# A change to a kernel

A Trainium2 kernel in raw Bass. Each change is traced through the code before it is run; then its result is given, and at the end why.

## The inputs

From the reference program:

~~~python
kernel_name = 'mk_adaln_d1_jaxref_r4_f8030c'
_drawn_inputs = setup_inputs
def setup_inputs(seed: int=0):
    np.random.seed(seed)
    _w = jnp.asarray
    def _L0_attn_setup():
        import jax, jax.numpy as jnp
        import numpy as np
        BATCH, SEQ, D_MODEL, D_STATE = (4, 1024, 512, 256)
        key = jax.random.key(seed)
        kx, kb, kc = jax.random.split(key, 3)
        x = jax.random.normal(kx, (BATCH, SEQ, D_MODEL), dtype=jnp.float32)
        B = jax.random.normal(kb, (D_STATE, D_MODEL), dtype=jnp.float32) * 0.01
        C = jax.random.normal(kc, (D_MODEL, D_STATE), dtype=jnp.float32) * 0.01
        D = jnp.zeros((D_MODEL,), dtype=jnp.float32)
        return {'x': x, 'B': B, 'C': C, 'D': D}
    _L0_attn_in = _L0_attn_setup()
    def _L0_ffn_setup():
        import jax, jax.numpy as jnp
        import numpy as np
        E = 8
        K = 2
        DIM = 512
        INTER = 352
        N_SHARED = 2
        STD = 0.02
        key = jax.random.key(seed)
        ks = jax.random.split(key, 9)
        B, S = (2, 512)
        return {'x': jax.random.normal(ks[0], (B, S, DIM), dtype=jnp.float32), 'gate_w': jax.random.normal(ks[1], (E, DIM), dtype=jnp.float32) * STD, 'router_bias': jnp.zeros((E,), dtype=jnp.float32), 'W1': jax.random.normal(ks[2], (E, DIM, INTER), dtype=jnp.float32) * STD, 'W3': jax.random.normal(ks[3], (E, DIM, INTER), dtype=jnp.float32) * STD, 'W2': jax.random.normal(ks[4], (E, INTER, DIM), dtype=jnp.float32) * STD, 'sw1': jax.random.normal(ks[5], (N_SHARED * INTER, DIM), dtype=jnp.float32) * STD, 'sw3': jax.random.normal(ks[6], (N_SHARED * INTER, DIM), dtype=jnp.float32) * STD, 'sw2': jax.random.normal(ks[7], (DIM, N_SHARED * INTER), dtype=jnp.float32) * STD}
    _L0_ffn_in = _L0_ffn_setup()
    _L0_c = _w((lambda *s: np.random.randn(*s).astype(np.float32) * 0.05)(1, 512))
    _L0_wmod = _w((lambda *s: np.random.randn(*s).astype(np.float32) * 0.05)(512, 6 * 512) * 512 ** (-0.5))
    _d = {'L0_attn_x': _L0_attn_in['x'], 'L0_attn_B': _L0_attn_in['B'], 'L0_attn_C': _L0_attn_in['C'], 'L0_attn_D': _L0_attn_in['D'], 'L0_ffn_gate_w': _L0_ffn_in['gate_w'], 'L0_ffn_router_bias': _L0_ffn_in['router_bias'], 'L0_ffn_W1': _L0_ffn_in['W1'], 'L0_ffn_W3': _L0_ffn_in['W3'], 'L0_ffn_W2': _L0_ffn_in['W2'], 'L0_ffn_sw1': _L0_ffn_in['sw1'], 'L0_ffn_sw3': _L0_ffn_in['sw3'], 'L0_ffn_sw2': _L0_ffn_in['sw2'], 'L0_c': _L0_c, 'L0_wmod': _L0_wmod}
    _x0 = _d['L0_attn_x']
    _d['L0_attn_x'] = jax.random.normal(jax.random.fold_in(jax.random.key(seed), 1), (1, 2048, 512), dtype=_x0.dtype)
    del _x0
    return _d
def setup_inputs(seed=0):
    import zlib
    import numpy as np
    out = dict(_drawn_inputs(seed))
    spreads = {'L0_attn_D': (0.0, 0.325), 'L0_ffn_router_bias': (0.0, 0.8)}
    factors = {'L0_attn_B': 6.532,
     'L0_attn_C': 6.521,
     'L0_ffn_gate_w': 8.0,
     'L0_ffn_W1': 7.96,
     'L0_ffn_W3': 7.806,
     'L0_ffn_W2': 7.794,
     'L0_ffn_sw1': 3.999,
     'L0_ffn_sw3': 3.911,
     'L0_ffn_sw2': 3.904}
    for name, (base, spread) in spreads.items():
        noise = np.random.default_rng([zlib.crc32(name.encode()), seed]).standard_normal(out[name].shape)
        drawn = base * np.exp(spread * noise) if base else spread * noise
        out[name] = jnp.asarray(drawn.astype(out[name].dtype))
    for name, factor in factors.items():
        out[name] = (out[name] * factor).astype(out[name].dtype)
    return out
~~~

## The kernel

This version passes the check below. Parts that the changes do not touch are left out, as marked.

~~~python
from contextlib import ExitStack
import concourse.bass as bass
from concourse import mybir
F32 = mybir.dt.float32
F32R = mybir.dt.float32r
BF16 = mybir.dt.bfloat16
I32 = mybir.dt.int32
U32 = mybir.dt.uint32
ALU = mybir.AluOpType
ACT = mybir.ActivationFunctionType
AX = mybir.AxisListType
P = 128
T, D, N, F, E = 2048, 512, 256, 352, 8
KD, KN = D // P, N // P
NT = T // P
NP = NT // 2
KF = -(-F // P)
FP = KF * P
UP = 2 * F
WSZ = KD * UP + KF * D
WDN = KD * UP
PIECES = [(0, WDN // 2), (WDN // 2, WDN), (WDN, WSZ)]
# ... lines 23 to 30 left out
BIG = 3.0e38
# ... lines 32 to 48 left out
def build(nc, x, ccol, wmod, bt, ct, dvec, gwt, rb, w_all, consts, out):
# ... lines 50 to 52 left out
    with ExitStack() as ctx:
        def sb(name, shape, dt=F32):
            return ctx.enter_context(nc.sbuf_tensor(name, shape, dt))
        def sem(name):
            return ctx.enter_context(nc.semaphore(name))
        bank = [ctx.enter_context(nc.psum_tensor(f"bank{i}", [P, 512], F32)) for i in range(8)]
# ... lines 59 to 61 left out
        ident = const("ident")
        tri_b = sb("tri_b", [P, P], BF16)
        ones_b = sb("ones_b", [P, P], BF16)
        x_all = sb("x_all", [P, NT, D])
        whi = sb("whi", [P, 2 * WSZ], F32R)
        wlo = sb("wlo", [P, 2 * WSZ], F32R)
        raw = sb("raw", [P, WSZ])
        mods = sb("mods", [P, 6, D])
        a12 = sb("a12", [P, 2, D])
        bhi = sb("bhi", [P, KD, N], F32R)
        blo = sb("blo", [P, KD, N], F32R)
        chi = sb("chi", [P, KN, D], F32R)
        clo = sb("clo", [P, KN, D], F32R)
        gw = sb("gw", [P, KD, E])
        rbias = sb("rbias", [P, E])
        cols = sb("cols", [P, 2, KD])
        bsa = sb("bsa", [P, KN])
# ... lines 79 to 83 left out
        tbuf = sb("tbuf", [P, 2, D])
        tmpa = sb("tmpa", [P, 2, D])
        h2 = sb("h2", [P, 2, D])
        thi = sb("thi", [P, KD, 2 * P], F32R)
        tlo = sb("tlo", [P, KD, 2 * P], F32R)
        st = sb("st", [P, KN, 2 * P])
        shi = sb("shi", [P, KN, 2 * P], F32R)
        slo = sb("slo", [P, KN, 2 * P], F32R)
        xtf = sb("xtf", [P, 2, D])
        bn1 = sb("bn1", [P, 2, 6])
        bn2 = sb("bn2", [P, 2, 6])
        mv1 = sb("mv1", [P, 2, 2])
# ... lines 96 to 98 left out
        rs1 = sb("rs1", [P, 2])
# ... lines 100 to 129 left out
        xbl = tlo[:, :, :].rearrange("p a b -> p (a b)").rearrange("p (b d) -> p b d", b=2)
# ... lines 131 to 134 left out
        xin = h2
        ybuf = tmpa
# ... lines 137 to 151 stand in the diff
        s_silb = sem("s_silb")
        s_mod = sem("s_mod")
        s_modc = sem("s_modc")
        s_colT = sem("s_colT")
        s_cols = sem("s_cols")
# ... lines 157 to 163 stand in the diff
        chain = sem("chain")
        pchain = sem("pchain")
        s_bn1, s_st1, s_rs1, s_ve1 = sem("s_bn1"), sem("s_st1"), sem("s_rs1"), sem("s_ve1")
        s_bn2, s_st2, s_rs2, s_ve2 = sem("s_bn2"), sem("s_st2"), sem("s_rs2"), sem("s_ve2")
        s_t = sem("s_t")
        s_tT = sem("s_tT")
        s_thi = sem("s_thi")
        s_tlo = sem("s_tlo")
        s_stp = sem("s_stp")
        s_tanh = sem("s_tanh")
        s_shi = sem("s_shi")
        s_slo = sem("s_slo")
        s_xa, s_xb, s_xd = sem("s_xa"), sem("s_xb"), sem("s_xd")
        s_at = sem("s_at")
        s_x1 = sem("s_x1")
# ... lines 179 to 194 left out
        for sec in "ASC":
            for n in ("xt", "xhi", "xlo", "up", "silu", "g", "gt", "ghi", "glo", "dn", "y", "idx"):
                q[sec, n] = sem(f"{n}_{sec}")
            q[sec, "xin"] = [sem(f"xin{j}_{sec}") for j in range(2)]
            q[sec, "ydma"] = [sem(f"ydma{j}_{sec}") for j in range(2)]
        s_gath = [sem(f"s_gath{j}") for j in range(2)]
# ... lines 201 to 206 stand in the diff
            with eng.Fori(5, NP) as it:
                body(it, 5, NP - 1)
            for it in range(NP, NP + 4):
                body(it, it, it)
# ... lines 211 to 222 left out
        def live(lag, lo, hi):
            return lo - lag >= 0 and hi - lag < NP
# ... lines 225 to 244 left out
        @block.sync
        def _(sp):
# ... lines 247 to 272 stand in the diff
            sp.dma_start(ys[SMIN * P:, :].rearrange("(s p) d -> p s d", p=P),
                         zrow[:, :].unsqueeze(1).to_broadcast([P, SMAX - SMIN, D])).then_inc(s_pad, 16)
            sp.dma_start(xs[E * R:, :], zrow[:, :]).then_inc(s_pad, 16)
            sp.wait_ge(s_mod, 6)
            for g in range(2, 4):
                tiles(g)
            def body(it, lo, hi):
                if live(3, lo, hi):
                    p = it - 3
                    left = value(sp, p * 64)
                    sp.wait_ge(s_nat, p * 16 + 16)
                    if is_last(lo):
                        sp.wait_ge(s_xd, NP)
                    elif lo > 3:
                        sp.wait_ge(s_scat, left)
                    sp.dma_start(hrow[is_last(lo)], hs[bass.ds(p * 2 * P, 2 * P), :].rearrange("(b p) d -> p b d", p=P)
                                 ).then_inc(s_hrow[is_last(lo)], 16)
                if live(2, lo, hi):
                    p = it - 2
                    sp.wait_ge(s_h2, p * 2 + 2)
                    sp.dma_start(hs[bass.ds(p * 2 * P, 2 * P), :].rearrange("(b p) d -> p b d", p=P),
                                 h2[:, :, :]).then_inc(s_nat, 16)
# ... lines 295 to 355 left out
        def _(pool):
# ... lines 357 to 376 left out
            def with_d(it, lo, hi):
                if live(1, lo, hi):
                    p = it - 1
                    pool.wait_ge(s_t, p * 2 + 2)
                    if lo > 1:
                        pool.wait_ge(s_xd, p)
                    for j in range(2):
                        pool.tensor_tensor(tmpa[:, j, :], tbuf[:, j, :], a12[:, 0, :], ALU.mult).then_inc(s_xa, 1)
                    pool.wait_ge(s_xa, p * 2 + 2)
                    for j in range(2):
                        pool.tensor_tensor(tmpa[:, j, :], tmpa[:, j, :], a12[:, 1, :], ALU.add).then_inc(s_xb, 1)
                    pool.wait_ge(s_xb, p * 2 + 2)
# ... lines 389 to 395 stand in the diff
                    pool.wait_ge(s_st2, p * 2 + 2)
                    pool.tensor_tensor(ve2[:, :], mv2[:, :, 1], eps_t[:, :], ALU.add).then_inc(s_ve2, 1)
                    pool.wait_ge(s_ve2, p + 1)
                    if lo > 2:
                        pool.wait_ge(s_h2, p * 2)
                    pool.tensor_tensor(rs2[:, :], ve2[:, :], mhalf[:, :], ALU.pow).then_inc(s_rs2, 1)
                if live(0, lo, hi):
                    pool.wait_ge(s_st1, it * 2 + 2)
                    pool.tensor_tensor(ve1[:, :], mv1[:, :, 1], eps_t[:, :], ALU.add).then_inc(s_ve1, 1)
                    pool.wait_ge(s_ve1, it + 1)
# ... lines 406 to 412 stand in the diff
                    fetch(0, WSZ, lambda: None)
                def scatter():
                    p = it - 3
                    landed, known = value(pool, p * 16 + 16), value(pool, p * KR + KR)
                    pool.wait_ge(s_fold, 1)
                    pool.wait_ge(s_hrow[is_last(lo)], 16 if is_last(lo) else landed)
                    pool.wait_ge(s_rt, known)
                    for j in range(2):
                        for k in range(2):
                            pool.indirect_dma_start(
                                xs[:, :], bass.IndirectOffsetOnAxis(ap=idx4[is_last(lo)][:, 2 * j + k:2 * j + k + 1],
                                                              axis=0),
                                hrow[is_last(lo)][:, j, :], None).then_inc(s_scat, 16)
                if live(3, lo, hi) and is_last(lo):
                    scatter()
                if live(3, lo, hi) and not is_last(lo):
                    scatter()
# ... lines 430 to 446 stand in the diff
            down_a = raw[:, WDN:WSZ].rearrange("p (m d) -> p m d", d=D)
            pool.tensor_tensor(down_a, down_a, mods[:, 5, :].unsqueeze(1).to_broadcast([P, KF, D]),
                               ALU.mult).then_inc(s_w2g, 1)
            iterations(pool, body, 3)
            def table(at, low_, high_):
                return pool.value_load(ti[0:1, bass.ds(at, 1)], min_val=low_, max_val=high_)
# ... lines 453 to 457 left out
            fetch(table(TB_ORDER + 1, 0, E), 0, lambda: pool.wait_ge(q["A", "dn"], NT))
# ... lines 459 to 487 left out
        def _(act):
            def hidden(p, j, lo):
                n = p * 2 + (j + 1)
                act.wait_ge(q["A", "up"], n)
                if lo > 3 or j:
                    act.wait_ge(q["A", "g"], p * 2 + j)
                act.activation(s1[:, :], bank[2][:, 0:F], ACT.Silu).then_inc(q["A", "silu"], 1)
                act.wait_ge(q["A", "gt"], n)
                if lo > 3 or j:
                    act.wait_ge(q["A", "dn"], p * 2 + j)
                act.activation(gth[:, :], bank[4 + j][:, 0:FP], ACT.Copy).then_inc(q["A", "ghi"], 1)
            def first_weights(k):
                a, b = PIECES[k]
                act.wait_ge(l_w0[k], 16)
# ... lines 502 to 520 stand in the diff
                    if lo > 3:
                        act.wait_ge(q["A", "up"], p * 2)
                        act.wait_ge(s_gate, p)
                    else:
                        act.wait_ge(s_gb, 1)
                    for j in range(2):
                        act.activation(xah[:, j, :], bank[4 + j][:, :], ACT.Copy).then_inc(q["A", "xhi"], 1)
                        act.activation(xtf[:, j, :], bank[4 + j][:, :], ACT.Copy).then_inc(s_xtf, 1)
                    act.wait_ge(s_gate, p + 1)
                    act.activation(sc[:, bass.ds(p * 2, 2), :],
                                   bank[7][:, 0:2 * E].rearrange("p (b e) -> p b e", b=2),
                                   ACT.Sigmoid).then_inc(s_sc, 1)
                    if lo == 3:
# ... lines 534 to 553 stand in the diff
                    hidden(it - 3, 1, lo)
            act.wait_ge(l_small, 32)
            act.activation(sil[:, :], c_in[:, :], ACT.Silu).then_inc(s_sil, 1)
# ... lines 557 to 571 stand in the diff
                act.activation(xbh[:, j, :], bank[j][:, :], ACT.Copy).then_inc(q["S", "xhi"], 1)
            def result(i, j, first):
# ... lines 574 to 576 left out
                act.activation(ybuf[:, j, :], bank[5 + j][:, :], ACT.Copy).then_inc(q["S", "y"], 1)
# ... lines 578 to 593 left out
            act.wait_ge(s_stp, NP)
# ... lines 595 to 599 left out
        def _(pe):
            def product(dst, pairs):
                n = len(pairs)
                for m, (ah, al, bh, bl) in enumerate(pairs):
                    pe.matmul(dst, ah, bh, start=(m == 0), stop=False)
                    pe.matmul(dst, ah, bl, start=False, stop=False)
# ... lines 606 to 634 stand in the diff
                return mm
            def up(sec, i, j, off, there=None):
                xh, xl = (xah, xal) if sec == "A" else (xbh, xbl)
                pe.wait_ge(q[sec, "xlo"], i * 2 + (j + 1))
                for m in range(KD):
                    a = slice(m * P, (m + 1) * P)
                    if there and m % (KD // 2) == 0:
                        pe.wait_ge(w_ready, there[m // (KD // 2)])
                    for h in range(2):
# ... lines 644 to 648 left out
                        mm = pe.matmul(dst, xl[:, j, a], wh, start=False, stop=(m == KD - 1))
                mm.then_inc(q[sec, "up"], 1)
            def down(sec, i, j, off, to, there=None):
# ... lines 652 to 654 left out
                for m in range(KF):
                    a = slice(m * P, (m + 1) * P)
                    w = off + (WDN + m * D)
                    wh, wl = whi[:, bass.ds(w, D)], wlo[:, bass.ds(w, D)]
# ... lines 659 to 661 left out
                    mm = pe.matmul(dst, gtl[:, a], wh, start=False, stop=(m == KF - 1))
                mm.then_inc(q[sec, "dn"], 1)
            def turn_g(dst):
# ... lines 665 to 703 stand in the diff
                    down("A", it - 4, 1, 0, 0)
                if is_last(lo):
                    last_tile()
                if live(3, lo, hi):
# ... lines 708 to 712 left out
                    for j in range(2):
                        for k in range(KD):
                            mm = pe.matmul(bank[7][:, j * E:(j + 1) * E], xtf[:, j, k * P:(k + 1) * P],
# ... lines 716 to 739 left out
                if live(3, lo, hi):
                    pe.wait_ge(s_xtf, (it - 3) * 2 + 2)
# ... lines 742 to 757 stand in the diff
                        ranks()
                if live(3, lo, hi):
                    p = it - 3
                    if lo > 3:
                        pe.wait_ge(q["A", "y"], (it - 4) * 2 + 1)
                    if lo == hi == 3:
                        pe.wait_ge(w_ready, NW)
# ... lines 765 to 779 stand in the diff
                transposes(bank[j], xin[:, j, :]).then_inc(q["S", "xt"], 1)
            off_b = [pe.alloc_register(f"off_b{j}") for j in range(2)]
            need_up = [pe.alloc_register(f"need_up{k}") for k in range(2)]
            need_dn = [pe.alloc_register(f"need_dn{j}") for j in range(2)]
            def look_up(n, j):
                pe.reg_mov(off_b[j], pe.value_load(ti[0:1, bass.ds(n + TB_OFF, 1)], min_val=0, max_val=WSZ))
                need = pe.value_load(ti[0:1, bass.ds(n + TB_NEED, 1)], min_val=NW, max_val=NW * (E + 1))
# ... lines 787 to 826 left out
        def _(dve):
            count = [0]
            def link(ins, wait=True):
                count[0] += 1
                ins.then_inc(chain, 1)
                if wait:
                    dve.wait_ge(chain, count[0])
            dve.wait_ge(l_small, 32)
            link(dve.tensor_copy(tri_b[:, :], const("tri")))
            link(dve.tensor_copy(ones_b[:, :], const("ones")))
# ... lines 837 to 848 stand in the diff
                dve.wait_ge(q["A", "silu"], n)
                if lo > 3 or j:
                    dve.wait_ge(q["A", "gt"], p * 2 + j)
                dve.tensor_tensor(gbuf[:, 0:F], s1[:, :], bank[3][:, 0:F], ALU.mult).then_inc(q["A", "g"], 1)
            def low_a(p, j, lo):
                dve.wait_ge(q["A", "ghi"], p * 2 + (j + 1))
                dve.tensor_tensor(gtl[:, :], bank[4 + j][:, 0:FP], gth[:, :].bitcast(F32),
                                  ALU.subtract).then_inc(q["A", "glo"], 1)
            def finish_a(p, j, lo):
                dve.wait_ge(q["A", "dn"], p * 2 + (j + 1))
                xt = x_all[:, bass.ds(p * 2 + j, 1), :].rearrange("p a d -> p (a d)")
                dve.tensor_tensor(xt, bank[j][:, :], xt, ALU.add).then_inc(q["A", "y"], 1)
            def route(it, lo, hi, *which):
# ... lines 862 to 867 left out
                for n in which:
                    if n == 0:
                        dve.wait_ge(s_sc, p + 1)
                        ins = dve.tensor_tensor(sel[:, :, :], sc[:, pair, :],
# ... lines 872 to 874 left out
                    if n in (1, 7):
                        ins = dve.tensor_reduce(rm[:, :], sel[:, :, :], AX.X, ALU.max)
                    if n in (2, 8):
                        ins = dve.tensor_tensor(ra[:, :, :], sel[:, :, :], of_both(rm), ALU.is_equal)
                    if n in (3, 9):
                        ins = dve.scalar_tensor_tensor(rc[:, :, :], ra[:, :, :], -float(E), io8, ALU.mult, ALU.add)
                    if n in (4, 10):
                        ins = dve.tensor_reduce(ri[:, :], rc[:, :, :], AX.X, ALU.min)
                    if n in (5, 11):
                        ins = dve.tensor_tensor(oh[n // 11][:, pair, :], io, of_both(ri), ALU.is_equal)
                    if n == 6:
                        ins = dve.scalar_tensor_tensor(sel[:, :, :], oh[0][:, pair, :], -BIG, sel[:, :, :],
                                                       ALU.mult, ALU.add)
                    if n == 12:
                        ins = dve.tensor_tensor(mask[:, :, :], oh[0][:, pair, :], oh[1][:, pair, :], ALU.add)
                    if n == 13:
                        dve.wait_ge(s_rank, p + 1)
                        ins = dve.tensor_tensor(rc[:, :, :], bank[7][:, 2 * E:4 * E].rearrange("p (t e) -> p t e", e=E),
                                                rbase[:, :].unsqueeze(1).to_broadcast([P, 2, E]), ALU.add)
                    if n == 14:
                        ins = dve.tensor_tensor(rbase[:, :], bank[7][:, 4 * E:5 * E], rbase[:, :], ALU.add)
# ... lines 896 to 906 left out
            S, J = SMAX, E + 2
# ... lines 908 to 919 left out
            done, used = (state[r0, S * E + n * J * E:S * E + (n + 1) * J * E].rearrange("o (s e) -> o s e", e=E)
# ... lines 921 to 943 left out
            def table_rest():
# ... lines 945 to 958 left out
                link(dve.tensor_reduce(tr[:, 1:1 + J], done, AX.X, ALU.add), False)
                link(dve.tensor_reduce(tr[:, 1 + J:1 + 2 * J], used, AX.X, ALU.add))
# ... lines 961 to 963 left out
            def first_weights(k):
                a, b = PIECES[k]
# ... lines 966 to 984 stand in the diff
                        dve.wait_ge(s_xtf, p * 2 + (j + 1))
                        dve.tensor_tensor(xal[:, j, :], bank[4 + j][:, :], xah[:, j, :].bitcast(F32),
                                          ALU.subtract).then_inc(q["A", "xlo"], 1)
                if live(2, lo, hi):
                    p = it - 2
                    dve.wait_ge(s_at, p + 1)
                    dve.wait_ge(s_xd, p + 1)
                    for j in range(2):
                        xt = x_all[:, bass.ds(p * 2 + j, 1), :].rearrange("p a d -> p (a d)")
# ... lines 994 to 1000 stand in the diff
                if live(2, lo, hi):
                    p = it - 2
                    done = value(dve, p * 2 + 2)
                    dve.wait_ge(l_small, 32)
                    dve.wait_ge(s_x1, done)
                    for j in range(2):
                        xt = x_all[:, bass.ds(p * 2 + j, 1), :].rearrange("p a d -> p (a d)")
                        dve.bn_stats(bn2[:, j, :], xt).then_inc(s_bn2, 1)
                if live(0, lo, hi):
                    done = value(dve, it * 2 + 2)
                    dve.wait_ge(l_small, 32)
# ... lines 1012 to 1017 stand in the diff
                    dve.wait_ge(s_bn2, done)
# ... lines 1019 to 1022 left out
                between(0)
                if live(3, lo, hi):
                    product_a(it - 3, 0, lo)
                between(1)
                if live(2, lo, hi):
                    p = it - 2
                    dve.wait_ge(s_st2, p * 2 + 2)
# ... lines 1030 to 1035 stand in the diff
                                                 ALU.subtract, ALU.mult).then_inc(s_u, 1)
                        between(2 + j)
                else:
                    between(2, 3)
                if live(4, lo, hi):
                    finish_a(it - 4, 1, lo)
# ... lines 1042 to 1047 stand in the diff
                        dve.scalar_tensor_tensor(h2[:, j, :], h2[:, j, :], rs2[:, j:j + 1], mods[:, 3, :],
                                                 ALU.mult, ALU.add).then_inc(s_h2, 1)
                        between(5 + j)
                else:
                    between(5, 6)
                if live(3, lo, hi) and not is_last(lo):
# ... lines 1054 to 1078 stand in the diff
                    table_rows()
                if lo == 3:
                    first_weights(2)
                if live(3, lo, hi):
                    product_a(it - 3, 1, lo)
                between(13, 14, 15)
                if live(3, lo, hi):
                    finish_a(it - 3, 0, lo)
                between(16)
                if live(3, lo, hi):
                    low_a(it - 3, 1, lo)
                between(17, 18, 19)
                if is_last(lo):
                    table_rest()
# ... lines 1093 to 1125 stand in the diff
            for g in range(2, 4):
                dve.wait_ge(l_x[g], 16)
            body(4, 4, 4)
            with dve.Fori(5, NP) as it:
                body(it, 5, NP - 1)
# ... lines 1131 to 1159 left out
            def finish(i, c, j):
                dve.wait_ge(q["S", "dn"], i * 2 + (j + 1))
                xt = x_all[:, bass.ds(c * 2 + j, 1), :].rearrange("p a d -> p (a d)")
# ... lines 1163 to 1187 left out
                dve.tensor_tensor(gbuf[:, 0:F], s1[:, :], bank[3][:, 0:F], ALU.mult).then_inc(q["S", "g"], 1)
# ... lines 1189 to 1262 left out
~~~

## The check

Each version is built for the chip and then run in the instruction-level simulator with its race detector on. The run must end, and the outputs must be finite and agree with the reference within bounds. A version can fail by a data race, a semaphore race, a deadlock, NaN or inf, wrong values, a read of memory that it has not written, or a refusal by the build. The simulator fills memory that was never written with NaN and refuses most reads of bytes that still belong to an earlier tile.

## Change 1, to the kernel above

~~~diff
--- before.py
+++ after.py
@@ -137,15 +137,16 @@
         hrow = [mods[:, 0:2, :], tmpa[:, :, :]]
         btr = xtf[:, :, :].rearrange("p b d -> p (b d)").rearrange("p (k n) -> p k n", k=KD)
         cga = h2
-        dbc = st[:, :, :].rearrange("p k n -> p (k n)")
+        dbc = a12[:, 1, :]
         silb = [gbuf[:, k * P:(k + 1) * P] for k in range(KF)] + [big3[:, 0:P]]
-        ring = [x_all[:, NT // 2 + r * KD:NT // 2 + (r + 1) * KD, :] for r in range(2)] + [
-            raw[:, r * KD * D:(r + 1) * KD * D].rearrange("p (k n) -> p k n", k=KD) for r in range(2)]
+        ring = [x_all[:, r:r + KD, :] for r in (NT // 2, NT // 2 + KD, KD)]
         l_small = sem("l_small")
         l_gate = sem("l_gate")
+        l_bt = sem("l_bt")
         l_attn = sem("l_attn")
         l_x = [sem(f"l_x{g}") for g in range(4)]
-        l_wm = [sem(f"l_wm{j}") for j in range(4)]
+        l_x23 = sem("l_x23")
+        l_wm = [sem(f"l_wm{j}") for j in range(3)]
         l_w0 = [sem(f"l_w0{k}") for k in range(NW)]
         s_w0 = sem("s_w0")
         s_sil = sem("s_sil")
@@ -157,7 +158,10 @@
         s_bsaT = sem("s_bsaT")
         s_ga, s_gb = sem("s_ga"), sem("s_gb")
         s_cga = sem("s_cga")
-        s_bhi = sem("s_bhi")
+        s_bhi, s_blo = sem("s_bhi"), sem("s_blo")
+        s_chi = sem("s_chi")
+        s_abs = sem("s_abs")
+        s_xu = sem("s_xu")
         s_fold = sem("s_fold")
         s_foldc = sem("s_foldc")
         s_a12 = sem("s_a12")
@@ -201,6 +205,7 @@
         s_c2, s_c3, s_c4 = sem("s_c2"), sem("s_c3"), sem("s_c4")
         block = ctx.enter_context(nc.Block())
         WM = [1, 0, 2, 4, 3, 5]
+        SLOT, LOADED, MBANK = [0, 1, 2, 0, 1, 0], [16, 16, 16, 32, 32, 48], [0, 1, 0, 1, 7, 4]
         def iterations(eng, body, first=0):
             for it in range(first, 5):
                 body(it, it, it)
@@ -247,26 +252,32 @@
             wm_v = wmod.rearrange("(k p) (j n) -> j p k n", p=P, j=6)
             x_v = x.rearrange("(g b p) d -> g p b d", b=4, p=P)
             def piece(i):
-                if i >= 4:
-                    sp.wait_ge(s_mod, i - 3)
-                sp.dma_start(ring[i % 4], wm_v[WM[i]]).then_inc(l_wm[i % 4], 16)
+                if i >= 3:
+                    sp.wait_ge(s_mod, [1, 2, 4][i - 3])
+                sp.dma_start(ring[SLOT[i]], wm_v[WM[i]]).then_inc(l_wm[SLOT[i]], 16)
             def tiles(g):
                 sp.dma_start(x_all[:, 4 * g:4 * g + 4, :], x_v[g]).then_inc(l_x[g], 16)
             sp.dma_start(c_in[:, :], ccol).then_inc(l_small, 16)
             sp.dma_start(cst[:, :], consts).then_inc(l_small, 16)
             piece(0)
+            sp.dma_start(x_all[:, 0:2, :], x_v[0][:, 0:2, :]).then_inc(l_x[0], 16)
             piece(1)
-            tiles(0)
+            sp.dma_start(x_all[:, 2:4, :], x_v[0][:, 2:4, :]).then_inc(l_x23, 16)
+            sp.dma_start(btr, bt).then_inc(l_bt, 16)
             piece(2)
-            sp.dma_start(btr, bt).then_inc(l_attn, 16)
+            sp.dma_start(cga[:, :, :], ct).then_inc(l_attn, 16)
             sp.dma_start(dbc, dvec.to_broadcast([P, D])).then_inc(l_attn, 16)
-            sp.dma_start(cga[:, :, :], ct).then_inc(l_attn, 16)
-            for i in range(3, 6):
-                piece(i)
-            sp.wait_ge(s_mod, 4)
-            for k, (a, b) in enumerate(PIECES):
+            piece(3)
+            def shared(k):
+                a, b = PIECES[k]
                 sp.dma_start(raw[:, a:b], w_all[SHARED_A * P:(SHARED_A + 1) * P, a:b]).then_inc(l_w0[k], 16)
+            shared(0)
+            shared(1)
+            piece(4)
+            sp.wait_ge(s_mod, 3)
             tiles(1)
+            piece(5)
+            shared(2)
             sp.dma_start(gw[:, :, :], gwt).then_inc(l_gate, 16)
             sp.dma_start(rbias[:, :], rb.to_broadcast([P, E])).then_inc(l_gate, 16)
             sp.wait_ge(pchain, 3)
@@ -389,7 +400,7 @@
                     xp = x_all[:, bass.ds(p * 2, 2), :]
                     pool.tensor_tensor(xp, xp, tmpa[:, :, :], ALU.add).then_inc(s_xd, 1)
             def body(it, lo, hi):
-                if lo > 1:
+                if lo > 2:
                     with_d(it, lo, hi)
                 if live(2, lo, hi):
                     p = it - 2
@@ -406,7 +417,7 @@
                     if lo > 0:
                         pool.wait_ge(s_t, it * 2)
                     pool.tensor_tensor(rs1[:, :], ve1[:, :], mhalf[:, :], ALU.pow).then_inc(s_rs1, 1)
-                if lo == 1:
+                if lo == 2:
                     with_d(it, lo, hi)
                 if lo == hi == 3:
                     pool.wait_ge(w_ready, NW)
@@ -430,17 +441,30 @@
                 if lo in (NP, NP + 1):
                     low(1, WSZ, [[0, 1], [2]][lo - NP])
             body(0, 0, 0)
+            pool.wait_ge(s_t, 2)
+            pool.wait_ge(s_modc, 1)
+            for j in range(2):
+                pool.tensor_tensor(tmpa[:, j, :], tbuf[:, j, :], mods[:, 1, :], ALU.mult).then_inc(s_xa, 1)
+            body(1, 1, 1)
+            pool.wait_ge(s_xa, 2)
+            pool.wait_ge(s_modc, 2)
+            for j in range(2):
+                pool.tensor_tensor(tmpa[:, j, :], tmpa[:, j, :], mods[:, 0, :], ALU.add).then_inc(s_xb, 1)
             pool.wait_ge(s_ga, 1)
-            pool.wait_ge(l_attn, 48)
+            pool.wait_ge(l_attn, 32)
             for n in range(KN):
                 pool.tensor_tensor(cga[:, n, :], cga[:, n, :], mods[:, 2, :], ALU.mult).then_inc(s_cga, 1)
             pool.tensor_tensor(a12[:, 0, :], dbc, mods[:, 2, :], ALU.mult).then_inc(s_a12, 1)
             pool.wait_ge(s_a12, 1)
+            pool.wait_ge(s_xb, 2)
+            for j in range(2):
+                pool.tensor_tensor(tmpa[:, j, :], tmpa[:, j, :], a12[:, 0, :], ALU.mult).then_inc(s_xu, 1)
+            pool.wait_ge(s_xu, 2)
+            pool.tensor_tensor(x_all[:, 0:2, :], x_all[:, 0:2, :], tmpa[:, :, :], ALU.add).then_inc(s_xd, 1)
             pool.tensor_tensor(a12[:, 1, :], a12[:, 0, :], mods[:, 0, :], ALU.mult).then_inc(s_a12, 1)
             pool.wait_ge(s_a12, 2)
             pool.tensor_tensor(a12[:, 0, :], a12[:, 0, :], mods[:, 1, :], ALU.mult).then_inc(s_a12, 1)
             pool.wait_ge(s_a12, 3)
-            body(1, 1, 1)
             body(2, 2, 2)
             pool.wait_ge(s_gb, 1)
             pool.wait_ge(l_w0[NW - 1], 16)
@@ -502,19 +526,30 @@
                 if k == NW - 1:
                     act.wait_ge(s_w2g, 1)
                 act.activation(whi[:, a:b], raw[:, a:b], ACT.Copy).then_inc(s_w0, 1)
+            def turned(p, lo):
+                act.wait_ge(s_tT, p + 1)
+                if lo > 1:
+                    act.wait_ge(s_stp, p)
+                for j in range(2):
+                    act.activation(thi[:, :, j * P:j * P + P],
+                                   bank[2 + j][:, :].rearrange("p (k m) -> p k m", k=KD),
+                                   ACT.Copy).then_inc(s_thi, 1)
+            def states(p, lo):
+                act.wait_ge(s_stp, p + 1)
+                if lo > 1:
+                    act.wait_ge(s_slo, p)
+                else:
+                    act.wait_ge(s_fold, 1)
+                for n in range(KN):
+                    act.activation(st[:, n, :], bank[6][:, n * 2 * P:(n + 1) * 2 * P], ACT.Tanh,
+                                   bias=bsa[:, n:n + 1]).then_inc(s_tanh, 1)
+                act.wait_ge(s_tanh, p * 2 + 2)
+                if lo > 1:
+                    act.wait_ge(s_at, p)
+                act.activation(shi[:, :, :], st[:, :, :], ACT.Copy).then_inc(s_shi, 1)
             def body(it, lo, hi):
                 if live(1, lo, hi):
-                    p = it - 1
-                    act.wait_ge(s_tT, p + 1)
-                    if lo > 1:
-                        act.wait_ge(s_stp, p)
-                    for j in range(2):
-                        act.activation(thi[:, :, j * P:j * P + P],
-                                       bank[2 + j][:, :].rearrange("p (k m) -> p k m", k=KD),
-                                       ACT.Copy).then_inc(s_thi, 1)
-                    if lo == 1:
-                        first_weights(0)
-                        first_weights(1)
+                    turned(it - 1, lo)
                 if live(3, lo, hi):
                     p = it - 3
                     act.wait_ge(s_h2T, p + 1)
@@ -534,20 +569,7 @@
                         first_weights(2)
                     hidden(p, 0, lo)
                 if live(1, lo, hi):
-                    p = it - 1
-                    act.wait_ge(s_stp, p + 1)
-                    if lo > 1:
-                        act.wait_ge(s_slo, p)
-                    else:
-                        act.wait_ge(s_fold, 1)
-                        act.wait_ge(s_a12, 1)
-                    for n in range(KN):
-                        act.activation(st[:, n, :], bank[6][:, n * 2 * P:(n + 1) * 2 * P], ACT.Tanh,
-                                       bias=bsa[:, n:n + 1]).then_inc(s_tanh, 1)
-                    act.wait_ge(s_tanh, p * 2 + 2)
-                    if lo > 1:
-                        act.wait_ge(s_at, p)
-                    act.activation(shi[:, :, :], st[:, :, :], ACT.Copy).then_inc(s_shi, 1)
+                    states(it - 1, lo)
                 if is_last(lo):
                     pad(act, E - PAD_ACT, E, s_pad_act)
                 if live(3, lo, hi):
@@ -557,15 +579,26 @@
             def modulation(i):
                 m = WM[i]
                 act.wait_ge(s_mod, i + 1)
-                act.activation(mods[:, m, :], bank[i % 2][:, :], ACT.Identity,
+                act.activation(mods[:, m, :], bank[MBANK[i]][:, :], ACT.Identity,
                                bias=const("ones")[:, 0:1] if m in (1, 4) else zrow[:, 0:1]).then_inc(s_modc, 1)
             act.wait_ge(pchain, 3)
-            for i in range(4):
-                modulation(i)
-            body(1, 1, 1)
+            def magnitude(i):
+                act.wait_ge(s_mod, i + 1)
+                act.activation(mods[:, WM[i], :], bank[MBANK[i]][:, :], ACT.Abs, scale=2.0).then_inc(s_abs, 1)
+            modulation(0)
+            modulation(1)
+            turned(0, 1)
+            magnitude(2)
+            states(0, 1)
+            act.wait_ge(s_cga, KN)
+            act.activation(chi[:, :, :], cga[:, :, :], ACT.Copy).then_inc(s_chi, 1)
+            modulation(3)
+            first_weights(0)
+            turned(1, 2)
+            first_weights(1)
             modulation(4)
-            body(2, 2, 2)
-            modulation(5)
+            states(1, 2)
+            magnitude(5)
             iterations(act, body, 3)
             def high(i, j):
                 act.wait_ge(q["S", "xt"], i * 2 + (j + 1))
@@ -606,29 +639,25 @@
                     mm = pe.matmul(dst, al, bh, start=False, stop=(m == n - 1))
                 return mm
             def modulation(i):
-                pe.wait_ge(l_wm[i % 4], 16 * (i // 4 + 1))
-                if i >= 2:
-                    pe.wait_ge(s_modc, i - 1)
+                pe.wait_ge(l_wm[SLOT[i]], LOADED[i])
                 for k in range(KD):
-                    mm = pe.matmul(bank[i % 2][:, :], silb[k], ring[i % 4][:, k, :],
+                    mm = pe.matmul(bank[MBANK[i]][:, :], silb[k], ring[SLOT[i]][:, k, :],
                                    start=(k == 0), stop=(k == KD - 1))
                 mm.then_inc(s_mod, 1)
-            pe.wait_ge(s_silb, KD)
-            for i in range(3):
-                modulation(i)
-            pe.wait_ge(s_modc, 2)
-            for j in range(2):
-                for k in range(KD):
-                    mm = pe.transpose(bank[4 + j][:, k * P:(k + 1) * P], mods[:, j, k * P:(k + 1) * P], ident)
-            mm.then_inc(s_colT, 1)
-            modulation(3)
-            pe.wait_ge(s_cols, 1)
-            pe.wait_ge(l_attn, 48)
-            for n in range(KN):
-                for k in range(KD):
-                    mm = pe.matmul(bank[6][:, n:n + 1], btr[:, k, n * P:(n + 1) * P],
-                                   cols[:, 0, k:k + 1], start=(k == 0), stop=(k == KD - 1))
-            mm.then_inc(s_bsaT, 1)
+            def turn_columns():
+                pe.wait_ge(s_modc, 2)
+                for j in range(2):
+                    for k in range(KD):
+                        mm = pe.transpose(bank[4 + j][:, k * P:(k + 1) * P], mods[:, j, k * P:(k + 1) * P], ident)
+                mm.then_inc(s_colT, 1)
+            def state_bias():
+                pe.wait_ge(s_cols, 2)
+                pe.wait_ge(l_bt, 16)
+                for n in range(KN):
+                    for k in range(KD):
+                        mm = pe.matmul(bank[5][:, n:n + 1], btr[:, k, n * P:(n + 1) * P],
+                                       cols[:, 0, k:k + 1], start=(k == 0), stop=(k == KD - 1))
+                mm.then_inc(s_bsaT, 1)
             def transposes(dst, src):
                 for k in range(KD):
                     mm = pe.transpose(dst[:, k * P:(k + 1) * P], src[:, k * P:(k + 1) * P], ident)
@@ -665,39 +694,51 @@
                 for m in range(KF):
                     mm = pe.transpose(dst[:, m * P:(m + 1) * P], gbuf[:, m * P:(m + 1) * P], ident)
                 return mm
+            def turn_t(p, lo):
+                pe.wait_ge(s_t, p * 2 + 2)
+                if lo > 1:
+                    pe.wait_ge(s_tlo, p * 2)
+                if lo > 3:
+                    pe.wait_ge(q["A", "g"], (p - 3) * 2 + 2)
+                for j in range(2):
+                    mm = transposes(bank[2 + j], tbuf[:, j, :])
+                mm.then_inc(s_tT, 1)
+            def states(p, lo):
+                pe.wait_ge(s_thi, p * 2 + 2)
+                pe.wait_ge(s_tlo, p * 2 + 2)
+                if lo > 1:
+                    pe.wait_ge(s_tanh, p * 2)
+                for n in range(KN):
+                    t = slice(n * P, (n + 1) * P)
+                    mm = product(bank[6][:, n * 2 * P:(n + 1) * 2 * P],
+                                 [(bhi[:, k, t], blo[:, k, t], thi[:, k, :], tlo[:, k, :]) for k in range(KD)])
+                mm.then_inc(s_stp, 1)
+            def attention(p, lo):
+                pe.wait_ge(s_slo, p + 1)
+                if lo > 2:
+                    pe.wait_ge(s_x1, p * 2)
+                if lo > 3:
+                    pe.wait_ge(q["A", "y"], (p - 2) * 2 + 1)
+                for j in range(2):
+                    t = slice(j * P, (j + 1) * P)
+                    mm = product(bank[j][:, :], [(shi[:, n, t], slo[:, n, t], chi[:, n, :], clo[:, n, :])
+                                                 for n in range(KN)])
+                mm.then_inc(s_at, 1)
             def body(it, lo, hi):
                 if live(1, lo, hi):
-                    p = it - 1
-                    pe.wait_ge(s_t, p * 2 + 2)
-                    if lo > 1:
-                        pe.wait_ge(s_tlo, p * 2)
-                    if lo > 3:
-                        pe.wait_ge(q["A", "g"], (it - 4) * 2 + 2)
-                    for j in range(2):
-                        mm = transposes(bank[2 + j], tbuf[:, j, :])
-                    mm.then_inc(s_tT, 1)
+                    turn_t(it - 1, lo)
                 if live(3, lo, hi):
                     p = it - 3
                     pe.wait_ge(s_h2, p * 2 + 2)
                     if lo > 3:
                         pe.wait_ge(q["A", "glo"], p * 2)
+                    else:
+                        pe.wait_ge(s_gb, 1)
                     for j in range(2):
                         mm = transposes(bank[4 + j], h2[:, j, :])
                     mm.then_inc(s_h2T, 1)
                 if live(2, lo, hi):
-                    p = it - 2
-                    pe.wait_ge(s_slo, p + 1)
-                    if lo > 2:
-                        pe.wait_ge(s_x1, p * 2)
-                    if lo == 3:
-                        pe.wait_ge(s_modc, 6)
-                    if lo > 3:
-                        pe.wait_ge(q["A", "y"], (it - 4) * 2 + 1)
-                    for j in range(2):
-                        t = slice(j * P, (j + 1) * P)
-                        mm = product(bank[j][:, :], [(shi[:, n, t], slo[:, n, t], chi[:, n, :], clo[:, n, :])
-                                                     for n in range(KN)])
-                    mm.then_inc(s_at, 1)
+                    attention(it - 2, lo)
                 def last_tile():
                     if lo > 4:
                         pe.wait_ge(q["A", "y"], (it - 4) * 2)
@@ -742,16 +783,7 @@
                     pe.wait_ge(q["A", "g"], (it - 3) * 2 + 1)
                     turn_g(bank[4]).then_inc(q["A", "gt"], 1)
                 if live(1, lo, hi):
-                    p = it - 1
-                    pe.wait_ge(s_thi, p * 2 + 2)
-                    pe.wait_ge(s_tlo, p * 2 + 2)
-                    if lo > 1:
-                        pe.wait_ge(s_tanh, p * 2)
-                    for n in range(KN):
-                        t = slice(n * P, (n + 1) * P)
-                        mm = product(bank[6][:, n * 2 * P:(n + 1) * 2 * P],
-                                     [(bhi[:, k, t], blo[:, k, t], thi[:, k, :], tlo[:, k, :]) for k in range(KD)])
-                    mm.then_inc(s_stp, 1)
+                    states(it - 1, lo)
                 if live(3, lo, hi):
                     up("A", it - 3, 1, 0)
                     if not is_last(lo):
@@ -765,15 +797,27 @@
                     down("A", p, 0, 0, 0)
                     pe.wait_ge(q["A", "g"], p * 2 + 2)
                     turn_g(bank[5]).then_inc(q["A", "gt"], 1)
-            pe.wait_ge(s_fold, 1)
-            body(1, 1, 1)
+            pe.wait_ge(s_silb, KD)
+            modulation(0)
+            modulation(1)
+            turn_t(0, 1)
+            turn_columns()
+            modulation(2)
+            state_bias()
+            pe.wait_ge(s_blo, 1)
+            states(0, 1)
+            pe.wait_ge(s_modc, 2)
+            modulation(3)
+            turn_t(1, 2)
+            pe.wait_ge(s_foldc, 1)
+            pe.wait_ge(s_ga, 1)
+            pe.wait_ge(s_modc, 3)
+            attention(0, 2)
             modulation(4)
-            pe.wait_ge(s_foldc, 1)
-            pe.wait_ge(s_modc, 5)
+            states(1, 2)
+            pe.wait_ge(s_modc, 4)
+            modulation(5)
             pe.wait_ge(l_gate, 32)
-            body(2, 2, 2)
-            pe.wait_ge(s_x1, 2)
-            modulation(5)
             iterations(pe, body, 3)
             def turn(i, j):
                 pe.wait_ge(q["S", "xin"][j], i * 16 + 16)
@@ -837,12 +881,12 @@
             dve.wait_ge(s_sil, 1)
             for k in range(KD):
                 dve.tensor_scalar(silb[k], const("ones"), sil[:, k:k + 1], None, ALU.mult).then_inc(s_silb, 1)
-            def guard(m, t, done):
-                g, t1, t2 = mods[:, m, :], t[:, 0, :], t[:, 1, :]
-                link(dve.tensor_scalar(t1, g, 0.0, 2.0, ALU.is_ge, ALU.mult))
-                link(dve.scalar_tensor_tensor(t2, g, -1.0, g, ALU.mult, ALU.max))
-                link(dve.tensor_scalar(t2, t2, 0.25, None, ALU.max))
-                dve.scalar_tensor_tensor(g, t1, -1.0, t2, ALU.add, ALU.mult).then_inc(done, 1)
+            def guard(i, sign, done):
+                g, m = bank[MBANK[i]][:, :], mods[:, WM[i], :]
+                dve.wait_ge(s_mod, i + 1)
+                link(dve.tensor_scalar(sign, g, 0.0, 0.5, ALU.is_ge, ALU.subtract))
+                dve.wait_ge(s_abs, 1 if i == 2 else 2)
+                dve.scalar_tensor_tensor(m, m, 0.5, sign, ALU.max, ALU.mult).then_inc(done, 1)
             io, io8 = (const(n).rearrange("p (t e) -> p t e", e=E) for n in ("io", "io8"))
             def product_a(p, j, lo):
                 n = p * 2 + (j + 1)
@@ -966,19 +1010,34 @@
                 dve.wait_ge(s_w0, k + 1)
                 dve.tensor_tensor(wlo[:, a:b], raw[:, a:b], whi[:, a:b].bitcast(F32),
                                   ALU.subtract).then_inc(w_ready, 1)
+            def turned_low(p, lo):
+                dve.wait_ge(s_thi, p * 2 + 2)
+                if lo > 1:
+                    dve.wait_ge(s_stp, p)
+                for j in range(2):
+                    t = slice(j * P, (j + 1) * P)
+                    dve.tensor_tensor(tlo[:, :, t], bank[2 + j][:, :].rearrange("p (k m) -> p k m", k=KD),
+                                      thi[:, :, t].bitcast(F32), ALU.subtract).then_inc(s_tlo, 1)
+            def normalise(it, lo, after=lambda j: None):
+                dve.wait_ge(s_rs1, it + 1)
+                if lo > 0:
+                    dve.wait_ge(s_tT, it)
+                    dve.wait_ge(s_xa, it * 2)
+                for j in range(2):
+                    xt = x_all[:, bass.ds(it * 2 + j, 1), :].rearrange("p a d -> p (a d)")
+                    dve.tensor_scalar(tbuf[:, j, :], xt, mv1[:, j, 0:1], rs1[:, j:j + 1],
+                                      ALU.subtract, ALU.mult).then_inc(s_t, 1)
+                    after(j)
+            def states_low(p):
+                dve.wait_ge(s_shi, p + 1)
+                dve.tensor_tensor(slo[:, :, :], st[:, :, :], shi[:, :, :].bitcast(F32),
+                                  ALU.subtract).then_inc(s_slo, 1)
             def body(it, lo, hi):
                 def between(*which):
                     if not is_last(lo):
                         route(it, lo, hi, *which)
-                if live(1, lo, hi):
-                    p = it - 1
-                    dve.wait_ge(s_thi, p * 2 + 2)
-                    if lo > 1:
-                        dve.wait_ge(s_stp, p)
-                    for j in range(2):
-                        t = slice(j * P, (j + 1) * P)
-                        dve.tensor_tensor(tlo[:, :, t], bank[2 + j][:, :].rearrange("p (k m) -> p k m", k=KD),
-                                          thi[:, :, t].bitcast(F32), ALU.subtract).then_inc(s_tlo, 1)
+                if live(1, lo, hi) and lo > 1:
+                    turned_low(it - 1, lo)
                 if live(3, lo, hi):
                     p = it - 3
                     for j in range(2):
@@ -994,7 +1053,7 @@
                         dve.tensor_tensor(xt, bank[j][:, :], xt, ALU.add).then_inc(s_x1, 1)
                 if live(0, lo, hi):
                     if lo < 4:
-                        dve.wait_ge(l_x[lo // 2], 16)
+                        dve.wait_ge([l_x[0], l_x23, l_x[1], l_x[1]][lo], 16)
                     for j in range(2):
                         xt = x_all[:, bass.ds(it * 2 + j, 1), :].rearrange("p a d -> p (a d)")
                         dve.bn_stats(bn1[:, j, :], xt).then_inc(s_bn1, 1)
@@ -1012,6 +1071,8 @@
                     dve.wait_ge(s_bn1, done)
                     for j in range(2):
                         dve.bn_aggr(mv1[:, j, :], bn1[:, j, :]).then_inc(s_st1, 1)
+                    if lo == 1:
+                        return
                 if live(2, lo, hi):
                     done = value(dve, (it - 2) * 2 + 2)
                     dve.wait_ge(l_small, 32)
@@ -1030,6 +1091,8 @@
                     if lo > 2:
                         dve.wait_ge(s_h2T, p)
                         dve.wait_ge(s_nat, p * 16)
+                    else:
+                        dve.wait_ge(s_modc, 3)
                     for j in range(2):
                         xt = x_all[:, bass.ds(p * 2 + j, 1), :].rearrange("p a d -> p (a d)")
                         dve.scalar_tensor_tensor(h2[:, j, :], xt, mv2[:, j, 0:1], mods[:, 4, :],
@@ -1042,6 +1105,9 @@
                 between(4)
                 if live(2, lo, hi):
                     p = it - 2
+                    if lo == 2:
+                        first_weights(1)
+                        dve.wait_ge(s_modc, 4)
                     dve.wait_ge(s_rs2, p + 1)
                     dve.wait_ge(s_u, p * 2 + 2)
                     for j in range(2):
@@ -1054,25 +1120,11 @@
                     low_a(it - 3, 0, lo)
                 between(7, 8)
                 if live(0, lo, hi):
-                    dve.wait_ge(s_rs1, it + 1)
-                    if lo > 0:
-                        dve.wait_ge(s_tT, it)
-                        dve.wait_ge(s_xa, it * 2)
-                    for j in range(2):
-                        xt = x_all[:, bass.ds(it * 2 + j, 1), :].rearrange("p a d -> p (a d)")
-                        dve.tensor_scalar(tbuf[:, j, :], xt, mv1[:, j, 0:1], rs1[:, j:j + 1],
-                                          ALU.subtract, ALU.mult).then_inc(s_t, 1)
-                        between(9 + 2 * j, 10 + 2 * j)
+                    normalise(it, lo, lambda j: between(9 + 2 * j, 10 + 2 * j))
                 else:
                     between(9, 10, 11, 12)
-                if lo == 1:
-                    first_weights(0)
-                    first_weights(1)
                 if live(1, lo, hi):
-                    p = it - 1
-                    dve.wait_ge(s_shi, p + 1)
-                    dve.tensor_tensor(slo[:, :, :], st[:, :, :], shi[:, :, :].bitcast(F32),
-                                      ALU.subtract).then_inc(s_slo, 1)
+                    states_low(it - 1)
                 if is_last(lo):
                     route(it, lo, hi, *range(13, KR))
                     low_a(it - 3, 0, lo)
@@ -1093,33 +1145,37 @@
             body(0, 0, 0)
             link(dve.tensor_copy(rbase[:, :], const("eoff")))
             link(dve.tensor_copy(ti[:, TB_PAR:TB_PAR + E + 4], const("par")[0:1, :]))
+            body(1, 1, 1)
             dve.wait_ge(s_colT, 1)
             for j in range(2):
                 cv = bank[4 + j][:, :].rearrange("p (k m) -> p k m", k=KD)[:, :, 0]
-                ins = dve.tensor_copy(cols[:, j, :], cv)
-                ins.then_inc(s_cols, 1) if j == 0 else link(ins)
-            dve.wait_ge(l_attn, 48)
+                dve.tensor_copy(cols[:, j, :], cv).then_inc(s_cols, 1)
+            dve.wait_ge(s_cols, 2)
+            dve.wait_ge(l_bt, 16)
             for k in range(KD):
                 dve.tensor_scalar(bhi[:, k, :], btr[:, k, :], cols[:, 1, k:k + 1], None, ALU.mult).then_inc(s_bhi, 1)
+            turned_low(0, 1)
+            dve.wait_ge(s_bhi, KD)
             for k in range(KD):
-                dve.wait_ge(s_bhi, k + 1)
-                dve.scalar_tensor_tensor(blo[:, k, :], btr[:, k, :], cols[:, 1, k:k + 1],
-                                         bhi[:, k, :].bitcast(F32), ALU.mult, ALU.subtract)
-            dve.wait_ge(s_modc, 3)
-            guard(2, tmpa, s_ga)
+                ins = dve.scalar_tensor_tensor(blo[:, k, :], btr[:, k, :], cols[:, 1, k:k + 1],
+                                               bhi[:, k, :].bitcast(F32), ALU.mult, ALU.subtract)
+            ins.then_inc(s_blo, 1)
+            guard(2, mods[:, 5, :], s_ga)
             dve.wait_ge(s_bsaT, 1)
-            dve.tensor_copy(bsa[:, :], bank[6][:, 0:KN]).then_inc(s_fold, 1)
-            dve.wait_ge(s_fold, 1)
+            dve.tensor_copy(bsa[:, :], bank[5][:, 0:KN]).then_inc(s_fold, 1)
+            normalise(1, 1)
+            dve.wait_ge(s_chi, 1)
             dve.wait_ge(s_cga, KN)
-            link(dve.tensor_copy(chi[:, :, :], cga[:, :, :]))
             dve.tensor_tensor(clo[:, :, :], cga[:, :, :], chi[:, :, :].bitcast(F32), ALU.subtract).then_inc(s_foldc, 1)
-            body(1, 1, 1)
+            states_low(0)
+            first_weights(0)
             dve.wait_ge(s_foldc, 1)
             dve.wait_ge(l_gate, 32)
-            dve.wait_ge(s_modc, 5)
             body(2, 2, 2)
-            dve.wait_ge(s_modc, 6)
-            guard(5, xtf, s_gb)
+            dve.wait_ge(s_bsaT, 1)
+            dve.wait_ge(s_blo, 1)
+            dve.wait_ge(s_ga, 1)
+            guard(5, xtf[:, 0, :], s_gb)
             dve.wait_ge(s_gb, 1)
             link(dve.memset(gbuf[:, F:FP], 0.0))
             body(3, 3, 3)
~~~

### Trace

1. The hunks in order.
 - Names: `dbc` moves from `st` to `a12[:, 1, :]`; `ring` becomes three slots in `x_all` (tiles 8-11, 12-15, 4-7); new semaphores `l_bt`, `l_x23`, `s_blo`, `s_chi`, `s_abs`, `s_xu`.
 - Tables `SLOT`, `LOADED`, `MBANK` are added.
 - SP: loads are reordered and the x group 0 is split in two.
 - Pool: `with_d` for pair 0 is unrolled by hand around `body(1)`.
 - ACT: `turned`, `states`, `magnitude` and the `chi` copy; the prologue is flattened.
 - PE: `modulation` loses its `s_modc` wait; `turn_columns`, `state_bias` (bank 5), `turn_t`, `states`, `attention`; flat prologue.
 - DVE: `guard` reads a PSUM bank and `mods`; `turned_low`, `normalise`, `states_low`; `body(1)` returns early; flat prologue.

2. Ring slots. `SLOT` is 0,1,2,0,1,0. `piece(3)` waits `s_mod` 1, `piece(4)` waits 2, `piece(5)` waits 4; these are the completions of modulations 0, 1 and 3, the former users. `LOADED` 32, 32, 48 are the sums after those loads, and each increment on a shared semaphore is preceded by a completed use. `tiles(1)` overwrites x tiles 4-7 after `s_mod` 3, the last reader of slot 2. Tiles 8-15 wait for `s_mod` 6. All closed.

3. x group 0. DVE waits `[l_x[0], l_x23, l_x[1], l_x[1]][lo]`, so trips 0 to 3 each have their own loaded rows. Pool's `x_all[:, 0:2, :]` add follows `s_t` 2, which is after `normalise(0)` read those rows.

4. Is `dbc` in `a12[:, 1, :]` overwritten too early? `a12[:, 0, :]` is made from it and `s_a12` 1 is waited for before `a12[:, 1, :]` is rewritten. The `s_xu` 2 wait precedes the rewrite of `a12[:, 0, :]`. The arithmetic (t*m1 + m0)*Dg equals the folded form. `tmpa` is next written for pair 1 behind `s_xd` 1. Closed.

5. Counts. ACT raises `s_modc` for i = 0, 1, 3, 4, so four times, and `s_abs` twice. Readers: mods 1 at 1, mods 0 at 2, mods 4 at 3, mods 3 at 4. They match `WM`. No printed wait asks for 5 or 6 after the change.

6. PE writes to banks. Modulation 2 reuses bank 0 after `turn_columns` waited `s_modc` 2; modulation 3 reuses bank 1 under the same value. `attention(0, 2)` writes banks 0 and 1 after `s_ga` 1 and `s_modc` 3, so the guard, the Abs and modulation 3's readers are through. Bank 7 from modulation 4 is covered by `s_modc` 4; bank 4 from modulation 5 by `s_gb` before the h2 transposes. `state_bias` writes bank 5 after `s_cols` 2. Closed for TensorE.

7. Deadlock.
 - DVE: `body(1)` gives `s_st1` 4; Pool `body(1)` gives `s_rs1` 2. DVE waits `s_colT`, which needs `s_modc` 2 and `s_t` 2, both available.
 - `turned_low(0)` needs ACT `turned(0)`, which precedes `magnitude(2)`. PE states 0 needs `s_blo`, issued before the guard. The guard needs `s_mod` 3 and `s_abs` 1. `normalise(1)` needs `s_tT` 1, `s_xa` 2.
 - ACT: `states(0)` needs `s_stp` 1 and `s_fold`; chi needs Pool after `s_ga`. PE modulation 3 needs piece 3 only, and `turn_t(1)` needs `s_t` 4.
 - DVE `body(2)`: `first_weights(1)` needs ACT after `turned(1)`; `s_modc` 4 follows modulation 4, which PE issues after `attention(0)`. `normalise(2)` needs `s_rs1` 3 and `s_xa` 4; Pool issues both after `s_st2` 2. No cycle appears.

8. Scratch and aliases. `h2` holds `cga`: DVE waits `s_chi`, reads it for `clo`, waits `s_foldc`, and only then runs `body(2)`. `xtf` holds `btr`: `guard(5)` waits `s_bsaT` and `s_blo`. The scratch `mods[:, 5, :]` of `guard(2)` is rewritten after `s_mod` 6, itself behind `s_ga`. `silb` in `gbuf` is cleared only after `s_gb`. Closed.

9. Guard values. Abs with `scale=2.0` gives 2|g|; `sign` is (g >= 0) - 0.5; max with 0.5 times sign is ±max(|g|, 0.25), the old result.

10. Who touches the guard's bank while DVE reads it? `guard(2, ...)` does `dve.wait_ge(s_mod, 3)` and then reads `bank[MBANK[2]]`, bank 0, over 128 partitions and 512 columns. ACT's `magnitude(2)` does `act.wait_ge(s_mod, 3)` and then reads the same bank 0 in full. The wait `dve.wait_ge(s_abs, ...)` comes only after the linked `tensor_scalar`, so it guards `mods`, not the bank read. Nothing orders the two reads.

11. Could an earlier chain order them? DVE reaches the guard after `turned_low(0)`, whose `s_thi` comes from ACT's instruction before `magnitude(2)`; ACT then waits only for `s_mod` 3. No wait of ACT before the Abs depends on DVE's sign read. The same holds for `guard(5)`: DVE waits `s_mod` 6 and reads bank 4, while ACT after `states(1, 2)` waits the same value and reads bank 4.

12. Is a read against a read a fault? The Trainium skill's "PSUM — Partial Sum Buffer" page states that two different engines on one bank and quadrant at once raise the collision error, ScalarE read against VectorE read included, and return wrong data. The surrounding code respects this: `xal` needs only `xah`, yet DVE waits `s_xtf`, after ACT's second read of that bank; `turned_low` waits for both `s_thi`. The old guard read SBUF `mods` only. Whether the detector reports a pair of reads is not shown by the code.

13. Weighing. Loads, counts, aliases and wait cycles close. The unordered DVE and ACT reads of bank 0, repeated on bank 4, are the one open fault. The forecast is a PSUM bank conflict reported as a race, with doubt left by the read-only nature of the pair.

Verdict before the run: it fails with a data race (chance of passing: 40 in 100).

### Result

The version failed with a data race.

~~~text
PsumBankConflict: PSUM bank conflict (core 0): Activation READ(bank0) and the earlier DVE READ(bank0) both use PSUM bank 0, partitions 0-31, and nothing orders them: the earlier instruction is DVE instruction #31 and engine Activation is only synchronized with DVE instructions through #12.
Prior Instruction I-5069 : DVE TensorScalarPtr wait:S[s_mod]>=3 out=[dt.float32@mods_set+2560:[[3072, 128], [1, 512]]] in=[dt.float32@bank0_set:[[512, 128], [1, 512]], 0, 0.5] op0=AluOpType.is_ge reverse0=False op1=AluOpType.subtract reverse1=False apply_transpose=False is_tensor_scalar_addr=False is_scalar_tensor_tensor=False is_tensor_tensor_scan=False negate_second_output=False  update:S[chain]++1
Current Instruction I-1113 : ACT Activation wait:S[s_mod]>=3 out=[dt.float32@mods_set+1024:[[3072, 128], [1, 512]]] in=[dt.float32@bank0_set:[[512, 128], [1, 512]], 0, 2, 0] func=ActivationFunctionType.Abs  update:S[s_abs]++1
~~~

## Trying a fix

Step 10 found it: Activation's `Abs` and DVE instruction #31, the sign `tensor_scalar`, both wait only for `s_mod` 3 and read bank 0. Moving the `s_abs` wait before the sign orders both calls, bank 4 in `guard(5)` included.

~~~diff
--- before.py
+++ after.py
@@ -885,6 +885,6 @@
                 g, m = bank[MBANK[i]][:, :], mods[:, WM[i], :]
                 dve.wait_ge(s_mod, i + 1)
+                dve.wait_ge(s_abs, 1 if i == 2 else 2)
                 link(dve.tensor_scalar(sign, g, 0.0, 0.5, ALU.is_ge, ALU.subtract))
-                dve.wait_ge(s_abs, 1 if i == 2 else 2)
                 dve.scalar_tensor_tensor(m, m, 0.5, sign, ALU.max, ALU.mult).then_inc(done, 1)
             io, io8 = (const(n).rearrange("p (t e) -> p t e", e=E) for n in ("io", "io8"))
~~~

Each sign read now follows the completed `Abs` on its bank, and PE rewrites those banks only behind `s_ga` or `s_gb`. DVE already needed the same `s_abs` counts before finishing each guard, and nothing outside awaits the sign alone, so no new wait cycle arises. Counts and values stay. The remaining doubt is a second fault in the reordered prologue that this conflict hid. Chance of passing: 82 in 100.

The patched version passed the check.

The run confirms the order of the two reads on bank 0, and the same order on bank 4 through `s_abs` 2. The check passes, with no second fault behind the first. The patch cures the fault: the accesses themselves are now ordered, though the patched version was not run on a chip. It gives up the overlap of each sign read with its `Abs`, which the shared bank does not allow. No other printed place needs mending.

## Why change 1 failed

The Trainium skill's "PSUM — Partial Sum Buffer" page decides the case: accesses of two engines to one bank and 32-partition quadrant need an order, a ScalarE read beside a VectorE read included. It reports such pairs raising the collision error, with the colliding readers mostly getting wrong data, so on a chip the kernel could raise that error and compute wrong values when the reads overlap. Before the change the guard worked on `mods` in SBUF, where this rule does not apply.

The trace in hindsight. The forecast was right. Steps 10 and 11 decided it: no ACT wait up to the `Abs` depends on the sign read, and no DVE wait up to the sign read depends on the `Abs`. Step 12 supplied the rule, and its open doubt, whether the detector reports a pair of reads, is settled by the message. The second site, bank 4 in step 11, is not named in the message; the patched version orders it with `s_abs` 2. Step 8 closed `silb` for `gbuf` only; its fourth column block sits in `big3`, whose later users are left out. The passing run reports nothing there.

To carry over. When a change moves an elementwise read from an SBUF copy to the PSUM bank itself, list every access by another engine to that bank and quadrant, and check that a wait orders each one before or after the new read. Two reads by ScalarE and VectorE in one bank and quadrant need an order just as a read and a write do.
